# A change to a kernel

A Trainium2 kernel in raw Bass. Each change is traced through the code before it is run; then its result is given, and at the end why.

## The inputs

From the reference program:

~~~python
kernel_name = 'mk_gnn_resnorm_d2_gnn_r8_94ab34'
~~~

The reference program's inputs, by name, type and shape:

~~~text
x: float32 [6250, 128]
src: int32 [100000]
dst: int32 [100000]
edge_type_32: int32 [100000]
edge_weight1: float32 [100000, 1]
L0_gnn_weight: float32 [8, 128, 128]
L0_gnn_w_comp: float32 [32, 8]
L0_gnn_loop_weight: float32 [128, 128]
L0_gnn_h_bias: float32 [128]
L1_gnn_theta_w: float32 [128, 128]
L1_gnn_phi_w: float32 [128, 128]
L1_gnn_fc1_w: float32 [128, 128]
L1_gnn_bn0_g: float32 [128]
L1_gnn_bn0_b: float32 [128]
L1_gnn_bn1_g: float32 [128]
L1_gnn_bn1_b: float32 [128]
~~~

## The kernel

This version passes the check below. Parts that the changes do not touch are left out, as marked.

~~~python
from contextlib import ExitStack
import concourse.bass as bass
from concourse import mybir
P = 128
F32 = mybir.dt.float32
BF16 = mybir.dt.bfloat16
I32 = mybir.dt.int32
ALU = mybir.AluOpType
ACT = mybir.ActivationFunctionType
AX = mybir.AxisListType
EPS = 1e-5
D = 128
TILE = 128
TPC = 4
CHUNK = TILE * TPC
CPG = 4
TPG = TPC * CPG
TPP = TPG // 2
GROUP = CHUNK * CPG
TNODES = 128
TNODES_BITS = 7
WIN = 80
TWIN = 24
WPB = 4
TPR = 8
ROW = TPR * TILE
SPAN = 1 << 13
def take(eng, sem, n=1):
    eng.wait_ge(sem, n)
    eng.sem_inc(sem, -n)
# ... lines 31 to 37 left out
def gnn_kernel(nc, x, src, dst, etype, norm, weight, w_comp, loop_w, h_bias,
# ... lines 39 to 41 left out
    R, B = w_comp.shape
    NW = (N + TNODES - 1) // TNODES
    NXW = (N + WIN - 1) // WIN
    NTW = (N + TWIN - 1) // TWIN
    LASTN = N - (NW - 1) * TNODES
    NBU = (NW + WPB - 1) // WPB
    NWP = NBU * WPB
    NG = (E + GROUP - 1) // GROUP
    NCH = NG * CPG
    NT = NG * TPG
    NR = NT // TPR
# ... lines 53 to 57 left out
    ZW = B * TWIN
    EVEN, ODD = NG - NG // 2, NG // 2
    assert NG % 2 == 1 and NBU % 2 == 1 and NW % 2 == 1
    assert 0 < LASTC <= CHUNK and NR * TPR == NT and FULLR == NR - 1 == WHOLE + 1 and LEDGE and NW > (NBU - 1) * WPB
    assert TPC * TPR == 2 * TPG and NC == NG // 2 + 1 and NR == (NC - 1) * TPC + 2
# ... lines 63 to 68 left out
    with ctx:
        atab = nc.dram_tensor("atab", [(NW + 1) * TNODES, 3 * D], BF16, kind="Internal").ap()
        btab = nc.dram_tensor("btab", [(NW + 1) * TNODES, D], F32, kind="Internal").ap()
        digits_d = nc.dram_tensor("digits_d", [2, NT * TILE], BF16, kind="Internal").ap()
        bounds_d = nc.dram_tensor("bounds_d", [NR, TPR // TPC], I32, kind="Internal").ap()
        firsts_d = nc.dram_tensor("firsts_d", [NR, TPR], I32, kind="Internal").ap()
        reaches_d = nc.dram_tensor("reaches_d", [NR, TPR], I32, kind="Internal").ap()
# ... lines 76 to 78 left out
        ACC = sb("ACC", [P, NWP * TNODES])
        iota_w = sb("iota_w", [P, TNODES])
# ... lines 81 to 91 left out
        normT = sb("normT", [P, NC * TPC * TPR])
# ... lines 93 to 102 left out
        G = sb("G", [P, 2, TPG, D])
# ... lines 104 to 106 left out
        oh_lo = sb("oh_lo", [P, 2, TPC, TNODES], BF16)
        oh_hi = sb("oh_hi", [P, 2, TPC, NW], BF16)
        small = sb("small", [P, 64])
        theta_s = sb("theta_s", [P, D])
        phi_s = sb("phi_s", [P, D])
        fc1_s = sb("fc1_s", [P, D])
        thph = sb("thph", [P, 2 * D])
        center = sb("center", [P, D])
        ctab = sb("ctab", [P, 3 * D])
        ssq = sb("ssq", [P, NWP])
        fc1T = sb("fc1T", [P, D])
        fc1sT = sb("fc1sT", [P, D])
        shift_row = sb("shift_row", [P, D])
        floor_row = sb("floor_row", [P, D])
        diag = sb("diag", [P, D])
        diag_t = sb("diag_t", [P, D])
        loop_s = sb("loop_s", [P, D])
        bn_in = sb("bn_in", [P, 5])
        stats = sb("stats", [P, 2 * CPG, 6])
        moments = sb("moments", [P, NG // 2 + 2 * CPG, 3])
        pair_mv = sb("pair_mv", [P, 2])
        ln_st = sb("ln_st", [P, NWP, 3])
        ln_mv = sb("ln_mv", [P, NWP, 2])
        ln_r = sb("ln_r", [P, NWP])
        rcnt = sb("rcnt", [P, NWP])
        cnt = sb("cnt", [P, NWP])
        cnt1 = sb("cnt1", [P, NWP])
        ln_b = sb("ln_b", [P, NWP])
        xn = sb("xn", [P, 2, WPB * D])
# ... lines 136 to 142 stand in the diff
            at[0] += n
            assert at[0] <= BIG_N
            return BIG[:, at[0] - n:at[0]]
        stage = part(2 * GROUP).rearrange("p (s n) -> p s n", s=2)
        R2 = part(CPG * CHUNK).rearrange("p (s q d) -> p s q d", s=CPG, q=TPC)
        oh3 = part(GROUP)
        digits = oh3[0:2, :].bitcast(BF16).rearrange("p (s n) -> p s n", s=2)
        oh3 = oh3[:, 0:CPG * TPC * WIN].rearrange("p (s q n) -> p s q n", s=CPG, q=TPC)
        ast = part(WPB * 3 * D).bitcast(BF16).rearrange("p (s w a d) -> p s w a d", s=2, w=WPB, a=3)
        aw = part(CPG * 3 * D // 2).bitcast(BF16).rearrange("p (s a d) -> p s a d", s=CPG, a=3)
        awx = part(3 * D // 2).bitcast(BF16).rearrange("p (a d) -> p a d", a=3)
        at[0] = 2 * GROUP + CPG * CHUNK + GROUP
        XS = part(NWP * D).rearrange("p (w d) -> p w d", d=D)
        XC = part(WPB * D).rearrange("p (w d) -> p w d", d=D)
        square = R2[:, 0:3, :, :]
        hot = G[:, :, :, :].rearrange("p s t d -> p s (t d)")
# ... lines 159 to 165 stand in the diff
        basis = part(B * D).rearrange("p (k f) -> p k f", k=B)
        rel_oh = part(ROW // 2).bitcast(BF16)
        wbd = part(TPC * B)
        wbd_r = part(TPC * B)
        wbd_p = part(3 * TPC * B // 2).bitcast(BF16).rearrange("p (a n) -> p a n", a=3)
        p_int = part(2).bitcast(I32)
        xf, accf = flat(X[:, :, :]), ACC[:, :]
        XT = xf
        def rows(of, k, dt=F32):
            v = of[0:NR, ROW * k:ROW * (k + 1)]
            return (v if dt is F32 else v.bitcast(dt)).rearrange("p (b e) -> p b e", b=TPR)
        r_src, r_dst = (rows(xf, k, I32) for k in range(2))
        r_nrm, f_src, f_rel0, f_rel = (rows(xf, k) for k in range(2, 6))
        f_hi, f_lo, f_dst, f_min = (rows(accf, k) for k in range(4))
        i_rel, i_hi = (rows(accf, k, I32) for k in range(4, 6))
        a_hi = i_hi
        dig_hi, dig_lo = (bst[0:NR, k, :].bitcast(BF16).rearrange("p (b e) -> p b e", b=TPR) for k in range(2))
        t_min, t_max, t_first, t_reach, t_ext = (part(TPR)[0:NR, :] for _ in range(5))
        t_int = part(2 * TPR)[0:NR, :].bitcast(I32)
        e_reach = part(TPR)[0:NR, :].bitcast(I32)
        e_wide = part(1)[0:NR, :].bitcast(I32)
        e_first = part(TPR)[0:NR, :].bitcast(I32)
        CPR = TPR // TPC
        c_min, c_max, c_base = (part(CPR)[0:NR, :] for _ in range(3))
        c_ext = part(2 * CPR)[0:NR, :].bitcast(I32)
        c_win = part(CPR)[0:NR, :].bitcast(I32)
        PS = ctx.enter_context(nc.psum_tensor("PS", [P, 8, 512], F32))
        steps0 = PS[:, 6, 2 * P:2 * P + TWIN]
        steps_lo, steps_hi = PS[:, 6, 0:TNODES], PS[:, 6, TNODES:TNODES + NW]
# ... lines 195 to 228 left out
        loop_ps = sem("loop_ps")
        loop_done = sem("loop_done")
        x_gathered = [sem(f"x_gathered{i}") for i in range(2 * CPG)]
        soh_ready = sem("soh_ready")
        soh_free = sem("soh_free")
        z_ready = sem("z_ready")
        z_copied = sem("z_copied")
# ... lines 236 to 240 left out
        seg_ready = sem("seg_ready")
        seg_free = sem("seg_free")
        ohx_ready = sem("ohx_ready")
        segx_ready = sem("segx_ready")
        added = sem("added")
# ... lines 246 to 330 left out
        def in_batch(b):
            return slice(WPB * CUT[b], min(WPB * CUT[b + 1], NW))
        def store_unit(eng, u):
            full = min(len(real_windows(u)), NW - 1 - WPB * u)
            if full:
                eng.dma_start(out[u * WPB * TNODES:(u * WPB + full) * TNODES, :].rearrange("(w p) d -> p w d", p=P),
                              X[:, u * WPB:u * WPB + full, :]).then_inc(res_out, 16)
            if full < len(real_windows(u)):
                eng.dma_start(out[(NW - 1) * TNODES:N, :], X[0:LASTN, NW - 1, :]).then_inc(res_out, 16)
        def unit(t, u):
            return t[:, WPB * u:WPB * u + len(real_windows(u)), :]
        def windows_of(u):
            return range(NW - WPB * u + 1 if last(u, NBU) else WPB)
        def first_use(use):
            return isinstance(use, int) and use == 0
        def last(i, n):
            return isinstance(i, int) and i == n - 1
        def after(g, h, use, k):
            if k + 1 < CPG:
                return g, h, use, k + 1
            if last(g, NG):
# ... lines 352 to 357 left out
        def reaches_of(eng, c, n):
            return nc.values_load_multi_w_load_instructions(
                bounds[0:1, bass.ds(c, n)], engines=[eng.engine], min_val=SPAN, max_val=SPAN * (NXW + 1) - 1,
                skip_runtime_bounds_check_because="it is a count and a node")[1]
        def firsts_of(eng, t, n):
            return nc.values_load_multi_w_load_instructions(
                firsts[0:1, bass.ds(t, n)], engines=[eng.engine], min_val=0, max_val=N - 1,
                skip_runtime_bounds_check_because="it is a node")[1]
# ... lines 366 to 372 left out
        def tile_windows(eng, g, body, before):
            with eng.If(eng.value_load(wide[0:1, bass.ds(g, 1)], min_val=0, max_val=NTW) >= 1):
                before()
                with eng.Fori(0, TPG) as j:
                    reach = eng.value_load(reaches[0:1, bass.ds(TPG * g + j, 1)], min_val=SPAN, max_val=SPAN * (NTW + 1) - 1)
                    body(j, reach)
        def least_dst(eng, reach):
            return nc.s_assert_within(reach % SPAN, 0, N - 1, skip_runtime_bounds_check_because="it is a node")
# ... lines 381 to 388 left out
        def _(sp):
# ... lines 390 to 402 left out
            for q in range(TPC):
                sp.dma_start(wbd[q * R:(q + 1) * R, q * B:(q + 1) * B], w_comp).then_inc(wcomp_in, 16)
            sp.dma_start(basis, weight.rearrange("b d f -> d b f")).then_inc(wts_in, 16)
            for a, t in ((loop_s, loop_w), (theta_s, theta), (phi_s, phi), (fc1_s, fc1)):
# ... lines 407 to 419 left out
            for k, dg in enumerate((dig_hi, dig_lo)):
                sp.dma_start(digits_d[k, :].rearrange("(p b e) -> p b e", p=NR, e=TILE), dg).then_inc(rows_out, 16)
            sp.wait_ge(rows_out, 16 * 6)
            def first_pass(g, h, use):
                take(sp, xw_free)
                if last(g, NG):
                    sp.dma_start(xn[0:LASTN, h, 0:D], x[(NW - 1) * TNODES:N, :]).then_inc(x_in[h], 16)
                else:
                    sp.dma_start(xn[:, h, 0:D], x[bass.ds(g * TNODES, TNODES), :]).then_inc(x_in[h], 16)
                    if h == 0:
                        take(sp, typ_free)
                        if last(use + 1, NC):
# ... lines 432 to 443 left out
            def store_b(u, s, use):
                n = len(windows_of(u))
                take(sp, bst_ready)
                sp.dma_start(btab[bass.ds(u * (WPB * TNODES), n * TNODES), :].rearrange("(w p) d -> p w d", p=P),
                             bst[:, s, 0:n * D].rearrange("p (w d) -> p w d", w=n)).then_inc(bst_out[s], 16)
            by_pairs(sp, NBU, store_b)
            def store_a(u, s, use):
                n = len(windows_of(u))
                take(sp, ast_ready)
                sp.dma_start(atab[bass.ds(u * (WPB * TNODES), n * TNODES), :].rearrange("(w p) n -> p w n", p=P),
# ... lines 454 to 460 left out
            def load_windows(wide_chunks):
                def one(g, h, use):
                    for k in range(CPG):
                        if k == CPG // 2 and not last(g, NG):
# ... lines 465 to 481 left out
            def load_halves(i, h, use):
                if isinstance(i, int) and i < 2:
                    return
                for n in range(2):
                    c = slice(n * GROUP // 2, (n + 1) * GROUP // 2)
                    take(sp, half_free)
                    sp.dma_start(stage[:, h, c], spill[bass.ds(NG - 1 - i, 1), :, c].rearrange("o p n -> (o p) n")).then_inc(half_in[h][n], 16)
            def load_e(i, h, use):
                if isinstance(i, int) and i < 2:
# ... lines 491 to 504 left out
        def _(pool):
# ... lines 506 to 511 left out
            for t, step, n, cm in ((iota_w, 1, TNODES, 0), (win_off, WIN, NXW + 1, 0), (win_off0, TWIN, NTW + 1, 0), (node_col, WIN, NXW + 1, 1), (iota_h, 1, NW, 0)):
# ... lines 513 to 516 left out
            def gather_x():
                for g in range(NG):
                    for k in range(CPG):
                        take(pool, g_free)
                        for q in range(TPC):
                            t = TPC * k + q
                            nc.gpsimd.indirect_dma_start(
                                out=G[:, g % 2, t, :], out_offset=None, in_=x,
                                in_offset=bass.IndirectOffsetOnAxis(ap=srcT[:, TPG * g + t:TPG * g + t + 1], axis=0),
# ... lines 526 to 530 left out
            for g in range(NG):
                for k in range(CPG):
                    take(pool, g_free)
                    for q in range(TPC):
                        t = TPC * k + q
                        nc.gpsimd.indirect_dma_start(
                            out=G[:, g % 2, t, :], out_offset=None, in_=btab[:, :],
                            in_offset=bass.IndirectOffsetOnAxis(ap=srcT[:, TPG * g + t:TPG * g + t + 1], axis=0),
# ... lines 539 to 541 left out
            for w in range(NW):
                nc.gpsimd.tensor_scalar(XS[:, w, :], shift_row[:, :], cnt[:, w:w + 1], None, ALU.mult).then_inc(shift_ready, 1)
                nc.gpsimd.tensor_scalar(XC[:, w % WPB, :], X[:, w, :], cnt1[:, w:w + 1], None, ALU.mult).then_inc(scaled_x, 1)
                if w % WPB == WPB - 1 or w == NW - 1:
# ... lines 546 to 548 left out
                    nc.gpsimd.tensor_tensor(unit(XS, u), unit(XS, u), XC[:, 0:len(real_windows(u)), :], ALU.add).then_inc(xs_ready, 1)
# ... lines 550 to 554 left out
                    ins = nc.gpsimd.tensor_scalar(X[:, v, :], X[:, v, :], ln_st[:, v, 1:2], ln_r[:, v:v + 1], ALU.subtract, ALU.mult)
                ins.then_inc(res_ready["pool"], 1)
        @block.tensor
        def _(pe):
            pe.wait_ge(const_done, 9)
            arrays = iter(range(6))
            def to_columns(f):
                k = next(arrays)
                if k >= 3:
                    pe.wait_ge(cols_ready, k - 2)
                for b in range(TPR):
                    mm = pe.transpose(PS[:, 2 + 2 * (k % 3) + b // 4, (b % 4) * NR:(b % 4 + 1) * NR], f[:, b, :], ident[0:NR, 0:NR])
                mm.then_inc(rows_T, 1)
            pe.wait_ge(src_rows, 1)
            to_columns(f_src)
            pe.wait_ge(rel0_rows, 1)
            to_columns(f_rel0)
            pe.wait_ge(edges_in["norm"], 48)
            to_columns(r_nrm)
            for f, ready in ((f_rel, rel_rows), (f_hi, hi_rows), (f_lo, lo_rows)):
                pe.wait_ge(ready, 1)
                to_columns(f)
            pe.wait_ge(wts_in, 16 * 10)
            pe.wait_ge(cols_ready, 6)
            for k, a in enumerate((theta_s, phi_s, fc1_s)):
                mm = pe.transpose(PS[:, 6, k * D:(k + 1) * D], a[:, :], ident[:, :])
            mm.then_inc(wT_ps, 1)
            pe.wait_ge(coef_consts, 1)
            def look_up_coef():
# ... lines 584 to 612 stand in the diff
                def one(g, h, use):
                    def whole_group():
                        for k in range(CPG):
                            reached(pe, "pe", x_gathered[CPG * h + k], 16 * TPC * (use + 1))
                        pe.sem_inc(group_in, 1)
                    def tile(j, reach):
                        def further(i):
                            take(pe, ohx_ready)
                            pe.matmul(PS[:, 6, 0:ZW], gx, sohx.rearrange("p k n -> p (k n)"), start=True, stop=True).then_inc(zx_ready, 1)
                            take(pe, zx_copied)
                            for b in range(B):
                                mm = pe.matmul(PS[:, 6, ZW:ZW + TWIN], basis[:, b, :], zsx[:, b, :], start=(b == 0), stop=(b == B - 1))
                            mm.then_inc(segx_ready, 1)
                        further_windows(pe, reach, further)
                    if wide_tiles:
# ... lines 628 to 644 stand in the diff
                if u >= CPG:
                    take(pe, bank_free)
                pe.matmul(PS[:, u % CPG, 0:n * D], ident[:, :], flat(unit(XS, u)), start=True, stop=False, skip_group_check=True)
            def turn_sums(u):
                n = len(real_windows(u))
                for w in real_windows(u):
                    v = WPB * u + w
                    mm = pe.matmul(PS[:, u % CPG, w * D:(w + 1) * D], ACC[:, v * TNODES:(v + 1) * TNODES], ident[:, :],
                                   start=False, stop=(w == n - 1), skip_group_check=True)
                mm.then_inc(sums_turned, 1)
            def centred(u, s, use):
                take(pe, xres_ready)
                take(pe, cb_free, 2)
                for w in windows_of(u):
                    for half in range(2):
                        mm = pe.matmul(PS[:, 2 * (u % 3) + half, w * D:(w + 1) * D], ACC[:, bass.ds((u * WPB + w) * TNODES, TNODES)],
                                       ctab[:, half * D:(half + 1) * D], start=True, stop=True, skip_group_check=True)
                mm.then_inc(cb_ps, 1)
            for u in range(NBU):
                centred(u, u % 2, u // 2)
            def dst_tables(u, s, use):
                take(pe, a_free)
                for w in windows_of(u):
                    mm = pe.matmul(PS[:, 6 + s, w * D:(w + 1) * D], ACC[:, bass.ds((u * WPB + w) * TNODES, TNODES)],
                                   ctab[:, 2 * D:3 * D], start=True, stop=True, skip_group_check=True)
                mm.then_inc(a_ps, 1)
            for u in range(NBU):
                dst_tables(u, u % 2, u // 2)
# ... lines 673 to 679 left out
            def edge_features(wide_chunks):
                def one(g, h, use):
                    for k in range(CPG):
# ... lines 683 to 686 left out
                        for q in range(TPC):
                            pe.matmul(PS[:, 2 + k, q * TILE:(q + 1) * TILE], G[:, h, TPC * k + q, :], ident[:, :],
                                      start=(q == 0), stop=False, skip_group_check=True)
# ... lines 690 to 694 left out
                        for a in range(3):
                            mm = pe.matmul(PS[:, 2 + k, :], aw[0:WIN, k, a, :], ohT[0:WIN, k % 2, :],
                                           start=False, stop=(a == 2), skip_group_check=True)
                        mm.then_inc(look_first if wide_chunks else look_done, 1)
                        take(pe, cnt_oh)
                        for q in range(TPC):
                            mm = pe.matmul(PS[:, 7, 0:NW], oh_lo[:, k % 2, q, :], oh_hi[:, k % 2, q, :],
                                           start=(isinstance(g, int) and g == 0 and k == 0 and q == 0),
                                           stop=(last(g, NG) and k == CPG - 1 and q == TPC - 1), skip_group_check=True)
                        mm.then_inc(cnt_done, 1)
                        def further(i):
                            take(pe, awx_in, 16)
                            take(pe, ohTx_ready)
                            for a in range(3):
                                mm = pe.matmul(PS[:, 2 + k, :], awx[0:WIN, a, :], ohTx[0:WIN, :],
                                               start=False, stop=(a == 2), skip_group_check=True)
                            mm.then_inc(lookx_done, 1)
# ... lines 712 to 717 left out
            def second_product(i, h, use):
                first = isinstance(i, int) and i == 0
                for k in range(CPG):
                    if first or k % 2 == 0:
# ... lines 722 to 730 left out
            def second_again(g, h, use, k):
                held = isinstance(g, int) and g < 2
# ... lines 733 to 736 left out
                for q in range(TPC):
                    t = TPC * k + q
                    mm = pe.matmul(PS[:, k, q * D:(q + 1) * D], hot[:, h, t * TILE:(t + 1) * TILE], fc1sT[:, :],
                                   start=True, stop=True)
                mm.then_inc(y_ready, 1)
            def sum_edges(wide_chunks):
                def one(g, h, use):
                    for k in range(CPG):
# ... lines 745 to 750 left out
                        for q in range(TPC):
                            mm = pe.matmul(PS[:, 4 + k, 0:WIN], R2[:, k, q, :], oh3[:, k, q, :],
                                           start=(q == 0), stop=(q == TPC - 1))
                        mm.then_inc(seg_ready, 1)
                        def further(i):
                            take(pe, ohx_ready)
                            for q in range(TPC):
                                mm = pe.matmul(PS[:, 4 + k, P:P + WIN], R2[:, k, q, :], ohx[:, q, :],
                                               start=(q == 0), stop=(q == TPC - 1))
                            mm.then_inc(segx_ready, 1)
                        if wide_chunks:
                            further_windows(pe, reach_of(pe, CPG * g + k), further)
                by_pairs(pe, NG, one)
            second_again(0, 0, 0, 0)
            second_again(0, 0, 0, 1)
            second_again(0, 0, 0, 2)
            by_width(pe, widest_chunk(pe), sum_edges)
            pe.wait_ge(xs_ready, NBU)
            for u in range(CPG):
                preset_bank(u)
            pe.wait_ge(sums_done, 1)
            for u in range(NBU):
                if u >= CPG:
                    preset_bank(u)
                turn_sums(u)
        @block.scalar
        def _(act):
            act.wait_ge(const_done, 9)
            act.activation(small[:, 60:61], ones[:, 0:1], ACT.Sqrt)
            act.wait_ge(edges_in["src"], 48)
            act.activation(f_src, r_src, ACT.Copy).then_inc(src_rows, 1)
            def columns(k, to):
                act.wait_ge(rows_T, k + 1)
                at_b = 2 + 2 * (k % 3)
                act.activation(to[:, 0:NT].rearrange("p (r a b) -> p a b r", a=2, b=TPR // 2), PS[:, at_b:at_b + 2, 0:TPR // 2 * NR].rearrange("p a (b r) -> p a b r", r=NR), ACT.Copy).then_inc(cols_ready, 1)
            columns(0, srcT)
            for k, to in enumerate((dst0T, normT, dstT, hiT, loT)):
                columns(k + 1, to)
            act.wait_ge(rows_used, 1)
            act.activation(ACC[:, :], ones[:, 0:1].to_broadcast([P, NWP * TNODES]), ACT.Copy, scale=0.0).then_inc(acc_zero, 1)
# ... lines 791 to 802 stand in the diff
                        act.sem_inc(xw_free, 1)
                        act.activation(XT[:, bass.ds(g * TNODES, TNODES)], PS[:, 7, 0:P], ACT.Copy).then_inc(xwT_ready, 1)
            by_pairs(act, NG, copy_z)
            def squares(u, s):
                take(act, cb_ps)
                for w in windows_of(u):
                    v = u * WPB + w
                    ins = act.activation(square[:, u % 3, w, :], PS[:, 2 * (u % 3), w * D:(w + 1) * D], ACT.Square,
                                         accum_out=ssq[:, bass.ds(v, 1)])
                ins.then_inc(squares_ready, 1)
            def src_tables(u, s, use):
                if not last(u, NBU):
                    squares(u + 1, 1 - s)
                n = len(windows_of(u))
                at_u = bass.ds(u * WPB, n)
                take(act, var_ready)
                act.activation(ln_mv[:, at_u, 1], ln_mv[:, at_u, 0], ACT.Sqrt).then_inc(sd_ready, 1)
                take(act, r_ready)
                if not first_use(use):
                    reached(act, "act", bst_out[s], 16 * use)
                for w in range(n):
                    ins = act.activation(bst[:, s, w * D:(w + 1) * D], PS[:, 2 * (u % 3) + 1, w * D:(w + 1) * D], ACT.Copy, scale=ln_r[:, bass.ds(u * WPB + w, 1)])
                ins.then_inc(act_self, 1)
                take(act, act_self)
                act.sem_inc(cb_free, 1)
                act.sem_inc(bst_ready, 1)
            squares(0, 0)
            for u in range(NBU):
# ... lines 831 to 861 left out
            def deviation(at):
                take(act, bn_var)
                act.activation(small[:, at + 3:at + 4], small[:, at + 2:at + 3], ACT.Sqrt).then_inc(bn_sd, 1)
            deviation(0)
            act.wait_ge(bn0_ready, 1)
            def relu_e(i, h, use):
                first = isinstance(i, int) and i == 0
                for n in range(2):
# ... lines 870 to 872 left out
                    c = slice(n * GROUP // 2, (n + 1) * GROUP // 2)
                    if first:
                        c = slice(n * GROUP // 2, n * GROUP // 2 + CHUNK)
                        act.activation(hot[:, h, c], stage[:, h, c], ACT.Relu, bias=small[:, 6:7],
                                       scale=small[:, 5:6]).then_inc(hot_ready, 1)
                        c = slice(n * GROUP // 2 + CHUNK, (n + 1) * GROUP // 2)
# ... lines 879 to 886 left out
            def relu_e_again(g, h, use):
# ... lines 888 to 891 left out
                for k in range(CPG):
                    c = slice(k * CHUNK, (k + 1) * CHUNK)
# ... lines 894 to 925 left out
        def _(dve):
# ... lines 927 to 935 left out
            step(dve.scalar_tensor_tensor(out=rel_col[:, :], in0=p_int[:, 1:2], scalar=-float(R), in1=p_int[:, 0:1],
                                          op0=ALU.mult, op1=ALU.add))
# ... lines 938 to 940 left out
            step(dve.tensor_tensor(f_min, f_min, f_dst, ALU.add))
# ... lines 942 to 944 left out
            step(dve.tensor_tensor(f_rel0, f_dst, each(t_first, TILE), ALU.subtract))
# ... lines 946 to 952 left out
            assert TWIN == 8 * 3 and N <= 8 * 1023
            step(dve.tensor_tensor(t_ext, t_max, t_first, ALU.subtract))
            step(dve.tensor_scalar(t_int[:, 0:TPR], t_ext, 0.0, None, ALU.max))
            step(dve.tensor_scalar(t_int[:, TPR:2 * TPR], t_int[:, 0:TPR], 3, None, ALU.arith_shift_right))
            step(dve.tensor_scalar(t_int[:, 0:TPR], t_int[:, TPR:2 * TPR], 683.0, None, ALU.mult))
            step(dve.tensor_scalar(t_int[:, TPR:2 * TPR], t_int[:, 0:TPR], 11, None, ALU.arith_shift_right))
            step(dve.tensor_copy(t_ext, t_int[:, TPR:2 * TPR]))
            dve.tensor_reduce(e_wide, t_ext, AX.X, ALU.max)
            dve.tensor_copy(e_first, t_first)
            step(dve.tensor_scalar(t_reach, t_first, float(SPAN), None, ALU.add))
            step(dve.scalar_tensor_tensor(out=e_reach, in0=t_ext, scalar=float(SPAN), in1=t_reach, op0=ALU.mult, op1=ALU.add))
# ... lines 964 to 970 left out
            step(dve.tensor_scalar(c_base, c_min, float(SPAN), None, ALU.add))
            step(dve.scalar_tensor_tensor(out=c_win, in0=c_ext[:, CPR:2 * CPR], scalar=float(SPAN), in1=c_base,
                                          op0=ALU.mult, op1=ALU.add))
# ... lines 974 to 976 left out
            step(dve.tensor_scalar(dig_hi, i_hi, float(TNODES), None, ALU.mult))
            step(dve.scalar_tensor_tensor(out=dig_lo, in0=i_hi, scalar=-float(TNODES), in1=i_rel, op0=ALU.mult, op1=ALU.add))
            dve.sem_inc(setup_out, 1)
            step(dve.tensor_scalar(a_hi, r_dst, TNODES_BITS, None, ALU.arith_shift_right))
            step(dve.tensor_copy(f_hi, a_hi))
            dve.sem_inc(hi_rows, 1)
            step(dve.scalar_tensor_tensor(out=f_lo, in0=f_hi, scalar=-float(TNODES), in1=f_dst, op0=ALU.mult, op1=ALU.add))
            dve.sem_inc(lo_rows, 1)
            dve.wait_ge(wcomp_in, 16 * TPC)
            for a in range(3):
                step(dve.tensor_copy(wbd_p[:, a, :], wbd if a == 0 else wbd_r))
                if a < 2:
                    step(dve.tensor_tensor(wbd_r, wbd if a == 0 else wbd_r, wbd_p[:, a, :], ALU.subtract))
            dve.sem_inc(coef_consts, 1)
            dve.wait_ge(wT_ps, 1)
            step(dve.tensor_copy(thph[:, 0:D], PS[:, 6, 0:D]))
            step(dve.tensor_copy(fc1T[:, :], PS[:, 6, 2 * D:3 * D]))
            step(dve.tensor_tensor(thph[:, D:2 * D], PS[:, 6, D:2 * D], thph[:, 0:D], ALU.subtract))
            dve.wait_ge(cols_ready, 6)
            step(dve.memset(normT[:, NT:], 0.0))
            step(dve.memset(X[:, NW - 1:NWP, :], 0.0))
            dve.sem_inc(rows_used, 1)
            dve.sem_inc(wT_done, 1)
            step(dve.tensor_copy(steps0, iota_w[:, 0:TWIN]))
            step(dve.memset(moments[:, 0:NG // 2, 0], float(2 * GROUP)))
            def one_hot_types():
                take(dve, typ_in, 16 * TPC)
                step(dve.tensor_scalar(rel_oh, typ_i, rel_col[:, :], None, ALU.is_equal))
                dve.sem_inc(typ_free, 1)
                dve.sem_inc(rel_oh_ready, 1)
            def scale_coef(c):
# ... lines 1008 to 1014 stand in the diff
            scale_coef(0)
            dve.wait_ge(bnd_in, 64)
            step(dve.tensor_reduce(widest_c[:, :], bounds[:, :], AX.X, ALU.max))
            step(dve.tensor_scalar(widest_c[:, :], widest_c[:, :], SPAN.bit_length() - 1, None, ALU.arith_shift_right))
            step(dve.tensor_scalar(widest_c[:, :], widest_c[:, :], 1.0, None, ALU.subtract))
            dve.sem_inc(widest_c_known, 1)
            dve.tensor_reduce(widest[:, :], wide_r[:, :], AX.X, ALU.max)
            step(dve.tensor_reduce(wide[:, :].rearrange("o (g n) -> o g n", n=1), wide_r[:, :].rearrange("o (g n) -> o g n", g=NG), AX.X, ALU.max))
            dve.sem_inc(wide_ready, 1)
            coefs = coef.rearrange("p t k -> p (t k)")
            def scaled_hot(g, p, j):
                t = TPG * g + TPP * p + j
                ins = dve.scalar_tensor_tensor(out=soh[:, p, j, :, :], in0=over(steps0, B, TWIN),
                                               scalar=dst0T[:, bass.ds(t, 1)], in1=each(coefs[:, bass.ds(t * B, B)], TWIN),
# ... lines 1029 to 1038 stand in the diff
                        t = TPG * g + j
                        def further(i):
                            take(dve, added)
                            step(dve.tensor_copy(gx, G[:, h, bass.ds(j, 1), :].rearrange("p o d -> p (o d)")))
                            step(dve.tensor_scalar(ohx[:, 0, 0:TWIN], iota_w[:, 0:TWIN], win_off0[:, bass.ds(i, 1)],
                                                   dst0T[:, bass.ds(t, 1)], ALU.add, ALU.is_equal))
                            step(dve.tensor_tensor(sohx, over(ohx[:, 0, 0:TWIN], B, TWIN), each(coefs[:, bass.ds(t * B, B)], TWIN), ALU.mult))
                            dve.sem_inc(ohx_ready, 1)
                            take(dve, zx_ready)
                            step(dve.tensor_copy(zsx.rearrange("p k n -> p (k n)"), PS[:, 6, 0:ZW]))
                            dve.sem_inc(zx_copied, 1)
                            take(dve, segx_ready)
                            accx = ACC[:, bass.ds(nc.s_assert_within(reach % SPAN + i * TWIN, 0, N - 1, skip_runtime_bounds_check_because="no window starts past the greatest dst"), TWIN)]
                            step(dve.tensor_tensor(accx, accx, PS[:, 6, ZW:ZW + TWIN], ALU.add))
                            dve.sem_inc(added, 1)
# ... lines 1054 to 1077 stand in the diff
                def one(g, h, use):
                    if wide_tiles:
                        tile_windows(dve, g, tile(g, h), lambda: take(dve, group_in))
                    half(g, h, use, 0)
                    half(g, h, use, 1)
                    acc = ACC[:, bass.ds(g * TNODES, TNODES)]
                    take(dve, loop_ps)
                    take(dve, added)
                    dve.scalar_tensor_tensor(out=acc, in0=PS[:, 7, P:2 * P], scalar=bn_in[:, 4:5], in1=acc,
# ... lines 1087 to 1098 stand in the diff
                step(dve.drain())
            take(dve, cw_ps)
            dve.tensor_copy(ctab[:, 0:D], center[:, :])
            dve.tensor_copy(ctab[:, D:2 * D], PS[:, 5, D:2 * D])
            step(dve.tensor_copy(ctab[:, 2 * D:3 * D], PS[:, 5, 0:D]))
            dve.sem_inc(seg_free, 2)
            dve.sem_inc(loop_done, 1)
            take(dve, acc_zero)
            dve.sem_inc(added, 1)
            by_width(dve, widest_tile(dve), add_messages)
            take(dve, added)
            take(dve, seg_free)
            dve.sem_inc(cb_free, 6)
            dve.sem_inc(a_free, 2)
            dve.sem_inc(as_free, 2)
            def residual0(u):
                cols = bass.ds(u * (WPB * TNODES), len(windows_of(u)) * TNODES)
                dve.scalar_tensor_tensor(out=ACC[:, cols], in0=ACC[:, cols], scalar=0.0, in1=XT[:, cols],
                                         op0=ALU.max, op1=ALU.add).then_inc(xres_ready, 1)
            def normalise0(u, s, use):
                n = len(windows_of(u))
                at_u = bass.ds(u * WPB, n)
                take(dve, squares_ready)
                step(dve.tensor_scalar(ln_mv[:, at_u, 0], ssq[:, at_u], 1.0 / D, EPS, ALU.mult, ALU.add))
                dve.sem_inc(var_ready, 1)
                if u + 3 < NBU:
                    residual0(u + 3)
                take(dve, sd_ready)
                step(dve.reciprocal(ln_r[:, at_u], ln_mv[:, at_u, 1]))
                dve.sem_inc(r_ready, 1)
                for w in range(n):
                    v = u * WPB + w
                    ins = dve.tensor_scalar(win(X, v), PS[:, 2 * (u % 3), w * D:(w + 1) * D], ln_r[:, bass.ds(v, 1)], None, ALU.mult)
                ins.then_inc(cb_free, 1)
            for u in range(3):
                residual0(u)
            for u in range(NBU):
                normalise0(u, u % 2, u // 2)
            def split_a(u, s, use):
                n = len(windows_of(u))
                take(dve, as_ready)
                if not first_use(use):
                    reached(dve, "dve", ast_out[s], 16 * use)
# ... lines 1142 to 1153 left out
            def count_hots(g, k):
                tiles = bass.ds(TPG * g + TPC * k, TPC)
                take(dve, cnt_done)
                dve.tensor_tensor(oh_lo[:, k % 2, :, :], over(steps_lo, TPC, TNODES), each(loT[:, tiles], TNODES), ALU.is_equal)
                dve.tensor_tensor(oh_hi[:, k % 2, :, :], over(steps_hi, TPC, NW), each(hiT[:, tiles], NW),
# ... lines 1159 to 1166 left out
            def chunk_stats(i, h, k):
                if last(i, NG):
# ... lines 1169 to 1172 left out
            def keep_pair(i, h, use):
                if h == 0 and not first_use(use):
                    take(dve, pair_known)
                    ins = dve.tensor_copy(moments[:, bass.ds(use - 1, 1), 1:3].rearrange("p o n -> p (o n)"), pair_mv[:, :])
                    if last(i, NG):
# ... lines 1178 to 1180 left out
            def first_moments(g, h, use, k):
# ... lines 1182 to 1184 left out
                cols = LASTC if last(g, NG) and k == CPG - 1 else CHUNK
                dve.bn_stats(chunk_stats(g, h, k), stage[:, h, k * CHUNK:k * CHUNK + cols])
            def edge_features(wide_chunks):
                def one(g, h, use):
# ... lines 1189 to 1205 left out
                    if last(g, NG):
# ... lines 1207 to 1216 left out
            def deviation(at, g):
                dve.drain()
                step(dve.bn_aggr(small[:, at + 1:at + 3], flat(moments[:, :, :])))
                step(dve.tensor_scalar(small[:, at + 2:at + 3], small[:, at + 2:at + 3], EPS, None, ALU.add))
                dve.sem_inc(bn_var, 1)
                step(dve.scalar_tensor_tensor(out=small[:, at + 7:at + 8], in0=small[:, at + 1:at + 2], scalar=-1.0,
                                              in1=bn_in[:, g:g + 1], op0=ALU.mult, op1=ALU.mult))
            def scale_and_shift(at, g, b):
                take(dve, bn_sd)
                step(dve.reciprocal(small[:, at + 4:at + 5], small[:, at + 3:at + 4]))
                dve.tensor_tensor(small[:, at + 5:at + 6], small[:, at + 4:at + 5], bn_in[:, g:g + 1], ALU.mult).then_inc(dve_self, 1)
                dve.scalar_tensor_tensor(out=small[:, at + 6:at + 7], in0=small[:, at + 7:at + 8], scalar=small[:, at + 4:at + 5],
                                         in1=bn_in[:, b:b + 1], op0=ALU.mult, op1=ALU.add).then_inc(dve_self, 1)
# ... lines 1230 to 1238 left out
            def second_moments(i, h, use):
                for k in range(CPG):
# ... lines 1241 to 1245 left out
                    if last(i, NG) and k == CPG - 1:
                        pairs_to_sums()
                    cols = LASTC if isinstance(i, int) and i == 0 and k == CPG - 1 else CHUNK
# ... lines 1249 to 1256 left out
            def edge_hots(g, k):
                tiles = bass.ds(TPG * g + TPC * k, TPC)
                dve.tensor_tensor(oh3[:, k % CPG, :, :], over(iota_w[:, 0:WIN], TPC, WIN), each(dstT[:, tiles], WIN), ALU.is_equal)
# ... lines 1260 to 1276 left out
            def add_sums(k, base):
                take(dve, seg_ready)
                take(dve, added)
                acc = ACC[:, bass.ds(base, WIN)]
                dve.tensor_tensor(acc, acc, PS[:, 4 + k, 0:WIN], ALU.add).then_inc(added, 1)
            def add_further(g, k, reach, base):
                def further(i):
                    for q in range(TPC):
                        t = TPG * g + TPC * k + q
                        step(dve.tensor_scalar(ohx[:, q, :], iota_w[:, 0:WIN], win_off[:, bass.ds(i, 1)],
                                               dstT[:, bass.ds(t, 1)], ALU.add, ALU.is_equal))
# ... lines 1288 to 1290 left out
                    take(dve, added)
                    dve.tensor_tensor(accx, accx, PS[:, 4 + k % CPG, P:P + WIN], ALU.add).then_inc(added, 1)
                further_windows(dve, reach, further)
            def sum_edges(wide_chunks):
                def one(g, h, use):
                    first = isinstance(g, int) and g == 0
                    if not wide_chunks:
                        reaches_g = [None, None, *reaches_of(dve, 0, 2)] if first else reaches_of(dve, CPG * g - 2, CPG)
                    for k in range(CPG):
                        if not (first and k < 2):
# ... lines 1301 to 1305 left out
                        if not (last(g, NG) and k == CPG - 1):
                            shifted((k + 1) % CPG)
                        if not (last(g, NG) and k >= CPG - 2):
# ... lines 1309 to 1316 left out
            dve.sem_inc(added, 1)
            shifted(0)
            by_width(dve, widest_chunk(dve), sum_edges)
            take(dve, added)
            dve.sem_inc(sums_done, 1)
            def add_x(u):
# ... lines 1323 to 1325 left out
                dve.tensor_tensor(unit(X, u), xT[:, u % 2, 0:n * D].rearrange("p (w d) -> p w d", w=n), unit(X, u),
                                  ALU.add).then_inc(x_added, 1)
# ... lines 1328 to 1333 left out
            def variances(b):
                dve.drain()
                step(dve.tensor_scalar(ln_mv[:, in_batch(b), 0], ln_st[:, in_batch(b), 2], 1.0 / D, EPS, ALU.mult, ALU.add))
# ... lines 1337 to 1376 left out
~~~

## The check

Each version is built for the chip and then run in the instruction-level simulator with its race detector on. The run must end, and the outputs must be finite and agree with the reference within bounds. A version can fail by a data race, a semaphore race, a deadlock, NaN or inf, wrong values, a read of memory that it has not written, or a refusal by the build. The simulator fills memory that was never written with NaN and refuses most reads of bytes that still belong to an earlier tile.

## Change 1, to the kernel above

~~~diff
--- before.py
+++ after.py
@@ -136,7 +136,7 @@
         xT = sb("xT", [P, 2, WPB * D])
         bst = sb("bst", [P, 2, WPB * D])
         resid = sb("resid", [P, WPB * D])
-        BIG_N = 15 * 1024
+        BIG_N = 18 * 1024
         BIG = sb("BIG", [P, BIG_N])
         at = [0]
         def part(n):
@@ -159,7 +159,7 @@
         at[0] = 0
         coef = part(NC * TPC * TPR * B).rearrange("p (t k) -> p t k", k=B)
         soh = part(2 * TPP * ZW).rearrange("p (s t k n) -> p s t k n", s=2, t=TPP, k=B)
-        zs = part(2 * TPP * ZW).rearrange("p (s t k n) -> p s t k n", s=2, t=TPP, k=B)
+        zs = part(2 * TPG * ZW).rearrange("p (s t k n) -> p s t k n", s=2, t=TPG, k=B)
         sohx = part(ZW).rearrange("p (k n) -> p k n", k=B)
         zsx = part(ZW).rearrange("p (k n) -> p k n", k=B)
         gx = part(D)
@@ -584,29 +584,31 @@
                 take(pe, rel_oh_ready)
                 for b in range(TPR):
                     for a in range(3):
-                        mm = pe.matmul(PS[:, 4, 2 * P + b * TPC * B:2 * P + (b + 1) * TPC * B], rel_oh[:, b * TILE:(b + 1) * TILE],
+                        mm = pe.matmul(PS[:, 7, 2 * P + b * TPC * B:2 * P + (b + 1) * TPC * B], rel_oh[:, b * TILE:(b + 1) * TILE],
                                        wbd_p[:, a, :], start=(a == 0), stop=(a == 2), skip_group_check=True)
                 return mm
             pe.wait_ge(wT_done, 1)
             look_up_coef().then_inc(coef_ps, 1)
             pe.matmul(PS[:, 5, 0:2 * D], center[:, :], thph[:, :], start=True, stop=True).then_inc(cw_ps, 1)
             pe.wait_ge(wide_ready, 1)
-            def scaled_sums(h, use, p):
-                take(pe, soh_ready)
-                for c in range(2):
+            def scaled_sums(h, use, p, chunks=(0, 1), copied=True):
+                if 0 in chunks:
+                    take(pe, soh_ready)
+                for c in chunks:
                     k = 2 * p + c
                     reached(pe, "pe", x_gathered[CPG * h + k], 16 * TPC * (use + 1))
-                    take(pe, z_copied)
+                    if copied:
+                        take(pe, z_copied)
                     for q in range(TPC):
                         mm = pe.matmul(PS[:, 2 * c + q // 2, (q % 2) * ZW:(q % 2 + 1) * ZW], G[:, h, TPC * k + q, :],
                                        soh[:, p, TPC * c + q, :, :].rearrange("p k n -> p (k n)"), start=True, stop=True)
                     mm.then_inc(z_ready, 1)
-            def basis_product(p, coef_too):
-                take(pe, seg_free)
-                if coef_too:
-                    look_up_coef()
+            def basis_product(h, half=None):
+                tiles = slice(0, TPG) if half is None else slice(TPP * half, TPP * (half + 1))
+                if half != 1:
+                    take(pe, seg_free)
                 for b in range(B):
-                    mm = pe.matmul(PS[:, 4 + p, 0:TPP * TWIN], basis[:, b, :], zs[:, p, :, b, :],
+                    mm = pe.matmul(PS[:, 4 + h, tiles.start * TWIN:tiles.stop * TWIN], basis[:, b, :], zs[:, h, tiles, b, :],
                                    start=(b == 0), stop=(b == B - 1), skip_group_check=True)
                 mm.then_inc(seg_ready, 1)
             def add_messages(wide_tiles):
@@ -628,17 +630,25 @@
                         tile_windows(pe, g, tile, whole_group)
                     scaled_sums(h, use, 0)
                     if not (isinstance(g, int) and g == 0):
-                        basis_product(1, False)
+                        basis_product(1 - h)
                     reached(pe, "pe", x_in[h], 16 * (use + 1))
                     take(pe, loop_done)
                     pe.transpose(PS[:, 7, 0:P], xn[:, h, 0:D], ident[:, :]).then_inc(xwT_ps, 1)
-                    scaled_sums(h, use, 1)
-                    basis_product(0, h == 0 and not last(g, NG))
+                    if last(g, NG):
+                        scaled_sums(h, use, 1, (0,))
+                        take(pe, z_copied)
+                        basis_product(h, 0)
+                    else:
+                        scaled_sums(h, use, 1)
                     take(pe, xwT_ready)
-                    pe.matmul(PS[:, 7, P:2 * P], loop_s[:, :], XT[:, bass.ds(g * TNODES, TNODES)], start=True, stop=True).then_inc(loop_ps, 1)
+                    mm = pe.matmul(PS[:, 7, P:2 * P], loop_s[:, :], XT[:, bass.ds(g * TNODES, TNODES)], start=True, stop=True, skip_group_check=True)
+                    if h == 0 and not last(g, NG):
+                        mm = look_up_coef()
+                    mm.then_inc(loop_ps, 1)
                 by_pairs(pe, NG, one)
+                scaled_sums((NG - 1) % 2, NG // 2, 1, (1,), copied=False)
                 take(pe, z_copied, 2)
-                basis_product(1, False)
+                basis_product((NG - 1) % 2, 1)
             by_width(pe, widest_tile(pe), add_messages)
             def preset_bank(u):
                 n = len(real_windows(u))
@@ -791,12 +801,12 @@
             act.sem_inc(z_copied, 2)
             def copy_z(g, h, use):
                 for k in range(CPG):
-                    p, c = k // 2, k % 2
+                    c = k % 2
                     take(act, z_ready)
                     act.sem_inc(g_free, 1)
                     if c == 1:
                         act.sem_inc(soh_free, 1)
-                    act.activation(zs[:, p, TPC * c:TPC * (c + 1), :, :].rearrange("p (a q) k n -> p a (q k n)", a=2),
+                    act.activation(zs[:, h, TPC * k:TPC * (k + 1), :, :].rearrange("p (a q) k n -> p a (q k n)", a=2),
                                    PS[:, 2 * c:2 * c + 2, 0:2 * ZW], ACT.Copy).then_inc(z_copied, 1)
                     if k == 2:
                         take(act, xwT_ps)
@@ -1008,7 +1018,7 @@
                 tiles = bass.ds(c * TPC * TPR, TPC * TPR)
                 nrm = normT[:, tiles].rearrange("p (q b o) -> p q b o", q=TPC, o=1).to_broadcast([P, TPC, TPR, B])
                 step(dve.tensor_tensor(coef[:, tiles, :].rearrange("p (q b) k -> p q b k", q=TPC),
-                                       PS[:, 4, 2 * P:2 * P + TPC * TPR * B].rearrange("p (b q k) -> p q b k", b=TPR, q=TPC),
+                                       PS[:, 7, 2 * P:2 * P + TPC * TPR * B].rearrange("p (b q k) -> p q b k", b=TPR, q=TPC),
                                        nrm, ALU.mult))
             one_hot_types()
             take(dve, coef_ps)
@@ -1029,10 +1039,10 @@
                                                op0=ALU.is_equal, op1=ALU.mult)
                 if j == TPP - 1:
                     ins.then_inc(soh_ready, 1)
-            def add_tile(at, p, t):
+            def add_tile(at, h, t):
                 acc = ACC[:, bass.ds(at, TWIN)]
                 take(dve, added)
-                dve.tensor_tensor(acc, acc, PS[:, 4 + p, t * TWIN:(t + 1) * TWIN], ALU.add).then_inc(added, 1)
+                dve.tensor_tensor(acc, acc, PS[:, 4 + h, t * TWIN:(t + 1) * TWIN], ALU.add).then_inc(added, 1)
             def add_messages(wide_tiles):
                 def tile(g, h):
                     def one(j, reach):
@@ -1054,24 +1064,22 @@
                         further_windows(dve, reach, further)
                     return one
                 def half(g, h, use, p):
-                    first = isinstance(g, int) and g == 0 and p == 0
-                    before = TPG * g - TPP if p == 0 else TPG * g
+                    first = isinstance(g, int) and g == 0
                     more = not last(g, NG)
                     if more and h == 0 and p == 0:
                         one_hot_types()
                     if not first:
-                        starts = firsts_of(dve, before, TPP)
-                        take(dve, seg_ready)
-                        if more and h == 0 and p == 1:
-                            scale_coef(use + 1)
+                        starts = firsts_of(dve, TPG * g - TPG + TPP * p, TPP)
+                        if p == 0:
+                            take(dve, seg_ready)
                     if more:
                         take(dve, soh_free)
                     for j in range(TPP):
                         if not first:
-                            add_tile(starts[j], 1 - p, j)
+                            add_tile(starts[j], 1 - h, TPP * p + j)
                         if more:
                             scaled_hot(g + 1, p, j)
-                    if not first:
+                    if not first and p == 1:
                         take(dve, added)
                         dve.sem_inc(added, 1)
                         dve.sem_inc(seg_free, 1)
@@ -1087,12 +1095,15 @@
                                              op0=ALU.add, op1=ALU.add).then_inc(added, 1)
                     take(dve, added)
                     dve.sem_inc(added, 1)
+                    if h == 0 and not last(g, NG):
+                        scale_coef(use + 1)
                     dve.sem_inc(loop_done, 1)
                 by_pairs(dve, NG, one)
-                starts = firsts_of(dve, TPG * NG - TPP, TPP)
-                take(dve, seg_ready)
-                for t in range(TPP):
-                    add_tile(starts[t], 1, t)
+                for p in range(2):
+                    starts = firsts_of(dve, TPG * (NG - 1) + TPP * p, TPP)
+                    take(dve, seg_ready)
+                    for j in range(TPP):
+                        add_tile(starts[j], (NG - 1) % 2, TPP * p + j)
             for p in range(2):
                 for j in range(TPP):
                     scaled_hot(0, p, j)
~~~

### Trace

1. Hunks in order.
   - `BIG_N`: 15·1024 to 18·1024 fp32 columns.
   - `zs`: second dim stays 2, third goes from TPP=8 to TPG=16 tiles; it is now indexed by group parity.
   - PE: the coefficient lookup moves from bank 4 to bank 7, columns 256 on. `scaled_sums` gains `chunks` and `copied`. `basis_product` covers 16 tiles in bank 4+h, or one half of them.
   - PE group body: one product per group, issued one group later; the last group is split in halves; the lookup follows the loop matmul and carries `loop_ps`.
   - ACT: copies into `zs[:, h, TPC*k...]`.
   - DVE: `scale_coef` reads bank 7, `add_tile` reads bank 4+h, `half` adds group g-1, `scale_coef` moves after the loop add, and the tail adds two halves.

2. Sizes. XS and XC end at 8192 + NWP·128 + 512, which must be at most 15360 in the old code, so NWP ≤ 52. The `rows(accf, 5)` view needs 6144 columns of ACC, so NWP ≥ 48, and an odd NBU gives NWP = 52. `PS[:, 2*c:2*c + 2, 0:2 * ZW]` needs ZW ≤ 256, so B ≤ 10. B = 8 fits the old 15360 almost exactly and is used below, giving ZW = 192.

3. Does BIG hold the new layout? With NG = 51 and NC = 26: coef 6656, soh 3072 (9728), zs 6144 (15872), sohx, zsx and gx 512 (16384), basis 1024 (17408), rel_oh 512 (17920), wbd parts 112 and p_int 2 (18034), setup parts 85 (18119). The limit is 18432, so the assertion closes. The whole SBUF grows by 12 KiB; the declarations needed for the total are left out, so that total stays open.

4. PSUM columns. A full product writes 16·24 = 384 columns of bank 4+h, inside 512. The lookup writes 256 to 256+32·8 = 512 of bank 7, beside the transpose at 0:128 and the loop at 128:256. Both fit.

5. Are the coefficients ordered in bank 7? The PE order is transpose, `take(pe, xwT_ready)`, loop matmul, `look_up_coef()`, then `mm.then_inc(loop_ps, 1)` on the last of them. DVE takes `loop_ps`, does the loop add, runs `scale_coef(use + 1)`, then increments `loop_done`. The next transpose into bank 7 follows `take(pe, loop_done)`. The initial `scale_coef(0)` precedes the first `loop_done` increment too. Group 2·use+2 needs chunk use+1, first used by `scaled_hot(g + 1, ...)` at g = 2·use+1, one group after it is written. The last call is at g = NG-3, with c = (NG-1)/2 = NC-1. `rel_oh` is rewritten only in a later h=0 group, after the `loop_ps` take. This closes.

6. Does `basis_product(1 - h)` read finished `zs`? `z_copied` starts at 2, so chunk n's take needs n-1 copies. After `scaled_sums(h, use, 0)` in group g the last n is 4g+1, so 4g copies are done: chunks 0 to 4g-1, all of group g-1. ACT overwrites that slot only with group g+1, after a `z_ready` from matmuls behind this product, and the Trainium skill's tensor engine page has matmuls start and complete in program order. This closes.

7. Last group. Chunk 4g+2 takes one, then `take(pe, z_copied)` takes the next: copies ≥ 4g+2, so chunks 4g and 4g+1 are in `zs` before `basis_product(h, 0)`. Chunk 4g+3 runs with `copied=False`; banks 2 and 3 were freed by the same take. `take(pe, z_copied, 2)` then needs all 4·NG copies. `NG // 2` equals the last use and `(NG - 1) % 2` is 0. Data dependencies on `zs` close.

8. Counts. `seg_free`: 2 initially, NG-1 from DVE (p == 1, g ≥ 1), NG taken by PE, leaving 1 for `take(dve, seg_free)` afterwards. `seg_ready`: NG-1 full products plus two halves; DVE takes NG-1 in `half` and two in the tail. `soh_free` and `soh_ready` keep two per group.

9. A cycle? DVE in group g waits `seg_ready` of group g-1, which PE issues after `scaled_sums(h, use, 0)`, whose `soh` DVE built in group g-1. The product of g-1 needs `seg_free` number g; the 2 initial ones and DVE's adds through group g-1 cover it. ACT's `xwT_ps` wait after k=2 is met, since PE transposes before chunk 2. The lookup's `rel_oh_ready` comes from the start of DVE's first half. No cycle.

10. Indices. `TPG * g - TPG + TPP * p` starts at group g-1's tile TPP·p, and `add_tile(starts[j], 1 - h, TPP * p + j)` reads its bank and columns. At g=0 nothing is added; at g=1 bank 4 is read; a middle even g reads bank 5 while PE fills bank 4 only in the next body. `seg_free` rises only after p == 1. In the steady state PE and DVE stay in different banks.

11. Does that still hold in the tail? PE writes half 0 of the last group with `basis_product(h, 0)`: h = 0, bank 4, columns 0:192, `seg_ready` +1. It then runs the loop matmul, chunk 3, `take(pe, z_copied, 2)` and `basis_product((NG - 1) % 2, 1)`: bank 4 again, columns 192:384. With `half == 1`, `if half != 1: take(pe, seg_free)` is skipped.
   DVE, after the last `loop_done`, takes the first `seg_ready` and runs eight `add_tile(starts[j], 0, j)` reading `PS[:, 4, 0:192]`. PE's second half waits only for ACT's copies; nothing from DVE stands between. Conversely, DVE needs only the first `seg_ready`, so it does not wait for half 1. The eight reads and eight matmul writes are unordered, in one bank and all four quadrants.

12. Are disjoint columns enough? The bytes differ, so the values would be right, and `start` clears only bits, after half 0 has finished. The Trainium skill's PSUM page says, though, that a TensorE write and a VectorE read in one bank and quadrant collide even at disjoint columns, and that ordering must go by bank × quadrant. The old tail had its two halves in banks 4 and 5, where this overlap was harmless. The kernel's own `take(pe, loop_done)` before a transpose into other columns of bank 7 keeps bank order.

13. Neighbours of the merged `zs`. Of the parts of other phases, only late XS and XC lie past the old end of `zs` at column 12800; the earlier aliases keep their offsets. This closes.

14. Ranking. The finding is the unordered bank-4 pair at the end of the message phase: DVE's adds of half 0 against PE's product of half 1. It exists whatever the timing, as no semaphore links them. The open SBUF sum is a lesser, earlier risk of refusal. A pass remains possible if the detector compares bytes only. The forecast is a PSUM bank conflict reported as a data race.

Verdict before the run: it fails with a data race (chance of passing: 30 in 100).

### Result

The version failed with a data race.

~~~text
PsumBankConflict: PSUM bank conflict (core 0): DVE READ(PS) and the earlier PE WRITE(PS) both use PSUM bank 4, partitions 0-31, and nothing orders them: the earlier instruction is PE instruction #1934 and engine DVE is only synchronized with PE instructions through #1922.
Prior Instruction I-8649 :  PE Matmult out=[dt.float32@PS_set+2240:[[4096, 128], [1, 192]]] in=[dt.float32@BIG_set+11176:[[18432, 128], [192, 8], [1, 24]], dt.float32@BIG_set+17024:[[18432, 128], [1, 128]]] start_tensor_calc=False stop_tensor_calc=True tile_size=(128, 128) tile_position=(0, 0)  update:S[seg_ready]++1
Current Instruction I-16110 : DVE TensorTensor out=[dt.float32@ACC_set:R[DVE_tmp_16113][[6656, 128], [1, 24]]] in=[dt.float32@ACC_set:R[DVE_tmp_16113][[6656, 128], [1, 24]], dt.float32@PS_set+2048:[[4096, 128], [1, 24]]] op=AluOpType.add  update:S[added]++1
~~~

## Trying a fix

Step 11 found it: PE #1934, ending at `PS_set+2240` (bank 4, column 192), is half 1; the DVE TensorTensor at `PS_set+2048` adds half 0, synchronized only through #1922. Half 1 needs bank 5 and its own `seg_free`, the one DVE took afterwards.

~~~diff
--- before.py
+++ after.py
@@ -606,8 +606,7 @@
             def basis_product(h, half=None):
                 tiles = slice(0, TPG) if half is None else slice(TPP * half, TPP * (half + 1))
-                if half != 1:
-                    take(pe, seg_free)
+                take(pe, seg_free)
                 for b in range(B):
-                    mm = pe.matmul(PS[:, 4 + h, tiles.start * TWIN:tiles.stop * TWIN], basis[:, b, :], zs[:, h, tiles, b, :],
+                    mm = pe.matmul(PS[:, 4 + (h if half is None else half), tiles.start * TWIN:tiles.stop * TWIN], basis[:, b, :], zs[:, h, tiles, b, :],
                                    start=(b == 0), stop=(b == B - 1), skip_group_check=True)
                 mm.then_inc(seg_ready, 1)
@@ -1104,5 +1103,5 @@
                     take(dve, seg_ready)
                     for j in range(TPP):
-                        add_tile(starts[j], (NG - 1) % 2, TPP * p + j)
+                        add_tile(starts[j], p, TPP * p + j)
             for p in range(2):
                 for j in range(TPP):
@@ -1119,5 +1118,4 @@
             by_width(dve, widest_tile(dve), add_messages)
             take(dve, added)
-            take(dve, seg_free)
             dve.sem_inc(cb_free, 6)
             dve.sem_inc(a_free, 2)
~~~

Half 1 now takes the last of 2 + (NG-1) `seg_free` counts, raised after DVE's bank 5 adds for group NG-2. That increment needs neither half, so no cycle forms. PE's NG+1 takes leave zero, as before, once DVE's take is gone. The halves then sit in banks 4 and 5. The remaining risk is in later phases that the stopped run never reached, and in left-out uses of `seg_free`; a pass is likely. Chance of passing: 86 in 100.

The patched version passed the check.

The pass confirms that half 1 in bank 5, behind its own `take(pe, seg_free)`, removes the reported pair, and that the counts end without a deadlock. The patched version was not run on a chip. It cures the fault: half 1 adds a wait for bank 5 to be emptied, and the split and merged products stay. The cause's "ending at `PS_set+2240`" is false: that write starts there and covers columns 192 to 383. Whether left-out lines use `seg_free` cannot be read here; the pass settles that risk for the patched version.

## Why change 1 failed

The deciding rule is the Trainium skill's PSUM page: order between engines goes by bank × quadrant, so disjoint columns of one bank do not separate a TensorE write from a VectorE read. Before the change, `4 + p` kept the two last halves in different banks, and each product had its own `take(pe, seg_free)`. On a chip nothing keeps the two apart either. Per that page, an overlap raises `PSUM_COLLISION` and gives wrong read data.

The trace in hindsight. Step 11 decided it, with step 12 supplying the bank rule; the named pair is the reported one.

Step 3 is false in "With NG = 51 and NC = 26". The message's operand offset 11176, less 1536 and 168, puts `zs` at 9472, so `coef` takes 6400 columns, NC = 25 and NG = 49. Its total "(18119)" is then 17863, still inside 18432. Step 13's "column 12800" is 12544.

Step 2's guess B = 8 is confirmed by the message's tile step of 192 and run of 24, since 192 = 8·24, and its NWP = 52 by the ACC row of 6656. Its "almost exactly" overstates the fit of the setup layout, which ends at 14791 of 15360 with these sizes. The whole-SBUF total rested on left-out lines; the build went through, which settles that doubt. Step 14's doubt about a detector that compares bytes only is settled: it compares banks.

To carry over. When a product is split so that its consumer can start on the first part, check that the second part's PSUM writes wait for the reader, or go to another bank or other quadrants whose own earlier readers are done; disjoint columns in one bank and quadrant do not suffice.
